# A change to a kernel

A Trainium2 kernel in raw Bass. Each change is traced through the code before it is run; then its result is given, and at the end why.

## The inputs

From the reference program:

~~~python
kernel_name = 'mk_prb_d1_jaxref_r8_4bef2e'
_drawn_inputs = setup_inputs
def setup_inputs(seed: int=0):
    np.random.seed(seed)
    _w = jnp.asarray
    def _L0_attn_setup():
        import jax, jax.numpy as jnp
        import numpy as np
        N_HEAD = 16
        HEAD_SIZE = 128
        EMBED = 128
        MULTI_HEAD_SIZE = HEAD_SIZE // N_HEAD
        B, S = (4, 256)
        key = jax.random.key(seed)
        k1, k2, k3, k4 = jax.random.split(key, 4)
        x = jax.random.normal(k1, (B, S, EMBED), dtype=jnp.float32)
        w_qkv = jax.random.normal(k2, (3 * HEAD_SIZE, EMBED), dtype=jnp.float32) * 0.02
        w_proj = jax.random.normal(k3, (EMBED, HEAD_SIZE), dtype=jnp.float32) * 0.02
        b_proj = jax.random.normal(k4, (EMBED,), dtype=jnp.float32) * 0.02
        return {'x': x, 'w_qkv': w_qkv, 'w_proj': w_proj, 'b_proj': b_proj}
    _L0_attn_in = _L0_attn_setup()
    def _L0_ffn_setup():
        import jax, jax.numpy as jnp
        import numpy as np
        D_IN, D_H, D_OUT = (128, 128, 128)
        D_MOE = 512
        N_EXPERTS = 8
        TOP_K = 2
        key = jax.random.key(seed)
        ks = jax.random.split(key, 10)
        s = lambda d: 1.0 / np.sqrt(d)
        x = jax.random.normal(ks[0], (2, 256, D_IN), dtype=jnp.float32)
        W_in = jax.random.normal(ks[1], (D_IN, D_H), dtype=jnp.float32) * s(D_IN)
        b_in = jnp.zeros((D_H,), jnp.float32)
        W_gate = jax.random.normal(ks[2], (D_H, N_EXPERTS), dtype=jnp.float32) * s(D_H)
        b_gate = jnp.zeros((N_EXPERTS,), jnp.float32)
        W1 = jax.random.normal(ks[3], (N_EXPERTS, D_H, D_MOE), dtype=jnp.float32) * s(D_H)
        b1 = jnp.zeros((N_EXPERTS, D_MOE), jnp.float32)
        W2 = jax.random.normal(ks[4], (N_EXPERTS, D_MOE, D_H), dtype=jnp.float32) * s(D_MOE)
        b2 = jnp.zeros((N_EXPERTS, D_H), jnp.float32)
        W_out = jax.random.normal(ks[5], (D_H, D_OUT), dtype=jnp.float32) * s(D_H)
        b_out = jnp.zeros((D_OUT,), jnp.float32)
        return {'x': x, 'W_in': W_in, 'b_in': b_in, 'W_gate': W_gate, 'b_gate': b_gate, 'W1': W1, 'b1': b1, 'W2': W2, 'b2': b2, 'W_out': W_out, 'b_out': b_out}
    _L0_ffn_in = _L0_ffn_setup()
    _d = {'L0_attn_x': _L0_attn_in['x'], 'L0_attn_w_qkv': _L0_attn_in['w_qkv'], 'L0_attn_w_proj': _L0_attn_in['w_proj'], 'L0_attn_b_proj': _L0_attn_in['b_proj'], 'L0_ffn_W_in': _L0_ffn_in['W_in'], 'L0_ffn_b_in': _L0_ffn_in['b_in'], 'L0_ffn_W_gate': _L0_ffn_in['W_gate'], 'L0_ffn_b_gate': _L0_ffn_in['b_gate'], 'L0_ffn_W1': _L0_ffn_in['W1'], 'L0_ffn_b1': _L0_ffn_in['b1'], 'L0_ffn_W2': _L0_ffn_in['W2'], 'L0_ffn_b2': _L0_ffn_in['b2'], 'L0_ffn_W_out': _L0_ffn_in['W_out'], 'L0_ffn_b_out': _L0_ffn_in['b_out']}
    _x0 = _d['L0_attn_x']
    _d['L0_attn_x'] = jax.random.normal(jax.random.fold_in(jax.random.key(seed), 1), (1, 2048, 128), dtype=_x0.dtype)
    del _x0
    return _d
def setup_inputs(seed=0):
    import zlib
    import numpy as np
    out = dict(_drawn_inputs(seed))
    spreads = {'L0_ffn_b_in': (0.0, 0.1),
     'L0_ffn_b_gate': (0.0, 0.1),
     'L0_ffn_b1': (0.0, 0.492),
     'L0_ffn_b2': (0.0, 0.356),
     'L0_ffn_b_out': (0.0, 0.1)}
    factors = {'L0_attn_w_qkv': 8.0, 'L0_attn_w_proj': 8.0, 'L0_attn_b_proj': 8.994}
    for name, (base, spread) in spreads.items():
        noise = np.random.default_rng([zlib.crc32(name.encode()), seed]).standard_normal(out[name].shape)
        drawn = base * np.exp(spread * noise) if base else spread * noise
        out[name] = jnp.asarray(drawn.astype(out[name].dtype))
    for name, factor in factors.items():
        out[name] = (out[name] * factor).astype(out[name].dtype)
    return out
~~~

## The kernel

This version passes the check below. Parts that the changes do not touch are left out, as marked.

~~~python
import concourse.bass as bass
from concourse import mybir
from contextlib import ExitStack
FP32 = mybir.dt.float32
FP32R = mybir.dt.float32r
I32 = mybir.dt.int32
ALU = mybir.AluOpType
ACT = mybir.ActivationFunctionType
AX = mybir.AxisListType
def attention_moe_kernel(nc, x, w_qkv, w_proj, b_proj, w_in, b_in, w_gate, b_gate,
                         w1, b1, w2, b2, w_out, b_out, out):
    P = 128
    S, D = x.shape[1], x.shape[2]
    NT = S // P
    NE, _, DM = w1.shape
    HC = DM // P
    BK = 512
    NR = S // BK
    TB = BK // P
    TOPK = 2
    SL = P
    MT = (TOPK * S + NE * (SL - 1)) // SL
    MS = MT + 1
    ER = 2 * DM + D + HC
    HW = D + NE
    HEADS = 16
    SCALE = 1.0 / float(D // HEADS) ** 0.5
    EPS = 1e-5
    LOWEST = -3.0e38
    GROUPS = [(0, 256), (256, 512), (768, 256), (1024, 512), (1536, 256), (1792, 256)]
    PRE = 3
    NG = len(GROUPS)
    SIZE = [n for _, n in GROUPS]
    CH = [BK // n for n in SIZE]
    STEPS = [NT // c for c in CH]
    FIRST = [sum(STEPS[:g]) for g in range(NG + 1)]
    TILES = [n // P for n in SIZE]
    PAIRS = [2 * t for t in TILES]
    FIRST_PAIR = [sum(PAIRS[:g]) for g in range(NG + 1)]
    ROUNDS = [t // 2 for t in TILES]
    FIRST_ROUND = [sum(ROUNDS[:g]) for g in range(NG + 1)]
    BASE_B = FIRST[PRE]
    LAST = FIRST[NG]
    PLAIN = FIRST[1]
    def group_of(i):
        return max(g for g in range(NG) if FIRST[g] <= i)
    def pairs_at(g, k):
        if g + 1 >= NG:
            return []
        n, room = PAIRS[g + 1], STEPS[g] - 3
        return [m for m in range(n) if 1 + (m * room) // n == k]
    def weighed_at(s):
        return [j for j in range(NT) if 5 + (13 * (j + 1)) // 8 == s]
    BLOCK_AT = {12: 0, 21: 1, 25: 2}
    ctx = ExitStack()
    with ctx:
        def sb(name, shape, dt=FP32):
            return ctx.enter_context(nc.sbuf_tensor(name, shape, dt))
        def sem(name):
            return ctx.enter_context(nc.semaphore(name))
        def raw(ap):
            return ap.bitcast(FP32)
        slots_in = nc.dram_tensor("slots_in", (MT * SL, D), FP32, kind="Internal").ap()
        slots_out = nc.dram_tensor("slots_out", (MT * SL, D), FP32, kind="Internal").ap()
        x_sb = sb("x_sb", [P, NT, D])
        xn = sb("xn", [P, NT, D])
        xn_hi = sb("xn_hi", [P, NT, D], FP32R)
        xn_lo = sb("xn_lo", [P, NT, D], FP32R)
        xnT_hi = sb("xnT_hi", [P, S], FP32R)
        xnT_lo = sb("xnT_lo", [P, S], FP32R)
        hl = sb("hl", [P, NT, HW])
        q_hi = sb("q_hi", [P, 2, BK], FP32R)
        q_lo = sb("q_lo", [P, 2, BK], FP32R)
        pf = sb("pf", [P, 3, BK])
        ph = sb("ph", [P, 3, BK], FP32R)
        pl = sb("pl", [P, 3, BK], FP32R)
        ut = sb("ut", [P, BK])
        o_sb = sb("o_sb", [P, 2, 2, D])
        wtab = sb("wtab", [P, NE, ER])
        wst = sb("wst", [P, 3, ER])
        mid = sb("mid", [P, 2, HC, SL])
        xg = sb("xg", [P, 4, D])
        xgT = sb("xgT", [P, 2, SL])
        y_sb = sb("y_sb", [P, 4, D])
        cT = sb("cT", [P, BK])
        ident = sb("ident", [P, HW])
        less0 = sb("less0", [P, P])
        tri = sb("tri", [P, P])
        ones = sb("ones", [P, P])
        w_raw = sb("w_raw", [P, 4, D])
        wdiff = sb("wdiff", [P, 3, D])
        w_in_raw = sb("w_in_raw", [P, D])
        b1_raw = sb("b1_raw", [NE * HC, P])
        winT = sb("winT", [P, D])
        mm_hi = sb("mm_hi", [P, D], FP32R)
        mm_lo = sb("mm_lo", [P, D], FP32R)
        hw_hi = sb("hw_hi", [P, HW], FP32R)
        hw_lo = sb("hw_lo", [P, HW], FP32R)
        wvT = sb("wvT", [P, D + 2])
        wpT = sb("wpT", [P, D])
        wo_sb = sb("wo_sb", [P, D])
        bsum = sb("bsum", [P, 2, D])
        bg_sb = sb("bg_sb", [P, NE])
        stats = sb("stats", [P, NT, 6])
        mv = sb("mv", [P, NT, 2])
        veps = sb("veps", [P, NT])
        std = sb("std", [P, NT])
        rstd = sb("rstd", [P, NT])
        newton = sb("newton", [P, NT])
        nmr = sb("nmr", [P, NT])
        part_max = sb("part_max", [P, 2, TB, 2])
        neg_max = sb("neg_max", [P, 2, TB])
        rinv = sb("rinv", [P, 2, 2])
        lg = sb("lg", [P, NT, NE])
        eq = sb("eq", [P, NT, NE])
        choice = sb("choice", [P, TOPK, NT, NE])
        slot_f = sb("slot_f", [P, TOPK, NT])
        both = sb("both", [P, NT, NE])
        desc = sb("desc", [P, NE])
        first_tile = sb("first_tile", [P, NE, NT])
        tot = sb("tot", [P, NE, NT])
        cum = sb("cum", [P, NE, NT])
        thr = sb("thr", [P, NT])
        over = sb("over", [P, NE, NT])
        tiles_e = sb("tiles_e", [P, NE])
        tiles_c = sb("tiles_c", [P, NE])
        tiles_x = sb("tiles_x", [P, NE])
        tile_no = sb("tile_no", [P, MS])
        cmp = sb("cmp", [P, MS, NE])
        texp_f = sb("texp_f", [P, MS])
        texp = sb("texp", [P, MS], I32)
        top1 = sb("top1", [P, NT])
        top2 = sb("top2", [P, NT])
        pick = sb("pick", [P, NT])
        gap = sb("gap", [P, NT])
        e2 = sb("e2", [P, NT])
        den = sb("den", [P, NT])
        gate1 = sb("gate1", [P, NT])
        gate2 = sb("gate2", [P, NT])
        slots = sb("slots", [P, TOPK, NT], I32)
        zero = wst[:, :, :].rearrange("p a n -> p (a n)")[:, 0:16 * D]
        z = wtab[:, 0:4, :].rearrange("p e n -> p (e n)")[:, 0:NT * TOPK * D].rearrange("p (j c d) -> p j c d", c=TOPK, d=D)
        ps = ctx.enter_context(nc.psum_tensor("ps", [P, 8, BK], FP32))
        MX, UB, MA, MB = 3, 5, 6, 7
        Z = {n: sem(n) for n in """
            qkv_loaded w_loaded b1_loaded wlate_loaded tab_loaded consts ones_ready zero_ready zeroed ln_link ln_std_in std_ready ln_bias_ready
            xn_ready xn_act_ready wdiff_ready wT_done wT_copied mm_lo_ready hw_done hw_hi_ready hw_lo_ready
            xT_done xT_hi xT_lo xnn_hi_ready xnn_lo_ready x_biased
            hl_done hl_ready route_link gap_ready e2_ready both_ready prefix_done prefix_read slots_ready experts_ready gates_ready
            scattered
            q_done q_hi_ready q_lo_ready max_done max_read neg_max_ready row_done row_ready
            st_done ph_done pf_done lo_done pv_done ut_copied out_done rinv_link o_ready proj_done x_added
            staged xgT_done xgT_ready l1_done mid_act_ready mid_dve_ready y_done y_ready
            z_weighed c_ready cT_done cT_copied wo_done moe_added stored
            """.split()}
        s_x = [sem(f"x_loaded{r}") for r in range(NR)]
        s_xg = [sem(f"xg_loaded{r}") for r in range(4)]
        s_y = [sem(f"y_stored{r}") for r in range(4)]
        s_z = [sem(f"z_loaded{j}") for j in range(NT)]
        def st_bank(i):
            return i % 3 if i < BASE_B else (i - BASE_B + 2) % 3
        def keys(i):
            g = group_of(i)
            k = i - FIRST[g]
            return [CH[g] * k + h for h in range(CH[g])]
        def cols(g, h):
            return slice(SIZE[g] * h, SIZE[g] * (h + 1))
        def pair_bank(g, m):
            return MX + 2 * (m % 2) if g == 0 else MX
        def hl_banks(r):
            b = 4 if r % 2 == 0 else 0
            return ps[:, b:b + 2, 0:2 * HW].rearrange("p b (j n) -> p b j n", n=HW)
        def y_bank(t):
            return UB if t % 2 == 0 else MB
        block = ctx.enter_context(nc.Block())
        @block.sync
        def _(sp):
            xv = x.rearrange("o (p j) e -> p (o j) e", p=P)
            for r in range(NR):
                sp.dma_start(x_sb[:, TB * r:TB * (r + 1), :], xv[:, TB * r:TB * (r + 1), :]).then_inc(s_x[r], 16)
            def rows(v, n):
                return v.rearrange("(a n) -> a n", a=1).to_broadcast([P, n])
            sp.dma_start(bsum[:, 0, :], rows(b_proj, D)).then_inc(Z["wlate_loaded"], 16)
            sp.dma_start(bsum[:, 1, :], rows(b_out, D)).then_inc(Z["wlate_loaded"], 16)
            sp.dma_start(wo_sb[:, :], w_out).then_inc(Z["wlate_loaded"], 16)
            RZ = MT * SL // P
            zv = slots_in.rearrange("(p r) d -> p (r d)", p=P)
            sp.wait_ge(Z["zero_ready"], 1)
            for a in range(0, RZ, 16):
                b = min(a + 16, RZ)
                sp.dma_start(zv[:, a * D:b * D], zero[:, 0:(b - a) * D]).then_inc(Z["zeroed"], 16)
            for e in range(NE):
                sp.dma_start(wtab[:, e, 0:DM], w1[e]).then_inc(Z["tab_loaded"], 16)
                sp.dma_start(wtab[:, e, DM:2 * DM].rearrange("p (c d) -> p c d", d=D),
                             w2[e].rearrange("(c p) d -> p c d", p=P)).then_inc(Z["tab_loaded"], 16)
            sp.dma_start(wtab[:, :, 2 * DM:2 * DM + D], b2.rearrange("(a e) d -> a e d", a=1).to_broadcast([P, NE, D])
                         ).then_inc(Z["tab_loaded"], 16)
            xg_src = slots_in.rearrange("(t p) d -> t p d", p=P)
            y_dst = slots_out.rearrange("(t p) d -> t p d", p=P)
            def load_xg(t):
                if t >= 4:
                    sp.wait_ge(Z["xgT_done"], t - 3)
                sp.dma_start(xg[:, t % 4, :], xg_src[t]).then_inc(s_xg[t % 4], 16)
            def store_y(t):
                sp.wait_ge(Z["y_ready"], t + 1)
                sp.dma_start(y_dst[t], y_sb[:, t % 4, :]).then_inc(s_y[t % 4], 16)
            sp.wait_ge(Z["scattered"], 16 * TOPK * NT)
            for t in range(4):
                load_xg(t)
            for t in range(MT):
                if t + 4 < MT:
                    load_xg(t + 4)
                store_y(t)
            ov = out.rearrange("o (p j) e -> p (o j) e", p=P)
            for r in range(NR):
                sp.wait_ge(Z["moe_added"], r + 1)
                sp.wait_ge(Z["x_added"], sum(q < BK * (r + 1) for q, _ in GROUPS))
                sp.dma_start(ov[:, TB * r:TB * (r + 1), :], x_sb[:, TB * r:TB * (r + 1), :]).then_inc(Z["stored"], 16)
            sp.wait_ge(Z["stored"], 16 * NR)
# ... lines 220 to 262 left out
            def load_experts(first, n):
                _, values = nc.values_load_multi_w_load_instructions(
                    texp[0:1, first:first + n], engines=[pool.engine], min_val=0, max_val=NE - 1,
                    skip_runtime_bounds_check_because="a count of experts that is clamped to the last one")
                experts.update({first + k: v for k, v in enumerate(values)})
            def stage(t):
                if t >= 3:
                    pool.wait_ge(Z["y_ready"], t - 2)
                pool.tensor_copy(wst[:, t % 3, :], wtab[:, bass.ds(experts[t], 1), :].rearrange("p a n -> p (a n)")
                                 ).then_inc(Z["staged"], 1)
            pool.wait_ge(Z["zeroed"], 16 * 3)
            pool.wait_ge(Z["slots_ready"], 1)
            def scatter(j):
                for c in range(TOPK):
                    pool.indirect_dma_start(out=slots_in, out_offset=bass.IndirectOffsetOnAxis(ap=slots[:, c, j:j + 1], axis=0),
                                            in_=hl[:, j, 0:D], in_offset=None).then_inc(Z["scattered"], 16)
# ... lines 279 to 301 left out
        def _(act):
# ... lines 303 to 310 left out
            def ln_sqrt(h):
                at = slice(NT // 2 * h, NT // 2 * (h + 1))
                act.wait_ge(Z["ln_std_in"], h + 1)
                act.activation(std[:, at], veps[:, at], ACT.Sqrt).then_inc(Z["std_ready"], 1)
# ... lines 315 to 320 left out
            def normalise(r):
                for j in range(TB * r + 2, TB * (r + 1)):
                    act.activation(xn[:, j, 1:D], x_sb[:, j, 1:D], ACT.Identity, bias=nmr[:, j:j + 1],
                                   scale=rstd[:, j:j + 1]).then_inc(Z["xn_act_ready"], 1)
            def xT_high(r):
                act.wait_ge(Z["xT_done"], r + 1)
                act.activation(xnT_hi[:, BK * r:BK * (r + 1)], ps[:, r, :], ACT.Copy).then_inc(Z["xT_hi"], 1)
            def hl_copy(r):
                act.wait_ge(Z["hl_done"], r + 1)
                act.activation(hl[:, TB * r:TB * (r + 1), :].rearrange("p (b j) n -> p b j n", b=2), hl_banks(r),
                               ACT.Copy).then_inc(Z["hl_ready"], 1)
# ... lines 332 to 348 left out
            def q_high(g):
                act.wait_ge(Z["q_done"], g + 1)
                act.activation(q_hi[:, g % 2, 0:SIZE[g]], ps[:, MA, 0:SIZE[g]], ACT.Copy).then_inc(Z["q_hi_ready"], 1)
            def row(g):
                act.wait_ge(Z["row_done"], g + 1)
                act.activation(q_hi[0:1, g % 2, 0:SIZE[g]], ps[0:1, MA, 0:SIZE[g]], ACT.Copy).then_inc(Z["row_ready"], 1)
# ... lines 355 to 361 left out
            def step(i):
                act.wait_ge(Z["st_done"], i + 1)
                if i >= 3:
                    act.wait_ge(Z["pv_done"], i - 2)
                if i >= PLAIN:
                    act.activation(ph[:, i % 3, :], ps[:, st_bank(i), :], ACT.Exp).then_inc(Z["ph_done"], 1)
                act.activation(pf[:, i % 3, :], ps[:, st_bank(i), :], ACT.Exp).then_inc(Z["pf_done"], 1)
            def copy_u(g):
                n = SIZE[g]
                act.wait_ge(Z["pv_done"], FIRST[g + 1])
                if g >= 1:
                    act.wait_ge(Z["out_done"], FIRST_ROUND[g])
                act.activation(ut[:, 0:n].rearrange("e (p j) -> e j p", j=NT),
                               ps[:, UB, 0:n].rearrange("e (j p) -> e j p", j=NT), ACT.Copy).then_inc(Z["ut_copied"], 1)
            def beside(g, k):
                if k == 0 and g + 1 < NG:
                    q_high(g + 1)
                if k == 1 and g not in (0, PRE):
                    copy_u(g - 1)
                if k == STEPS[g] - 2 and g + 1 < NG:
                    row(g + 1)
            for g in range(PRE):
                for k in range(STEPS[g]):
                    step(FIRST[g] + k)
# ... lines 386 to 389 left out
            def xgT_copy(t):
                act.wait_ge(Z["xgT_done"], t + 1)
                if t >= 2:
                    act.wait_ge(Z["l1_done"], 2 * (t - 1))
                act.activation(xgT[:, t % 2, :], ps[:, 4, 0:SL], ACT.Copy).then_inc(Z["xgT_ready"], 1)
            def mid_relu(t):
                act.wait_ge(Z["l1_done"], 2 * t + 1)
                if t >= 2:
                    act.wait_ge(Z["y_done"], t - 1)
                for c in range(2):
                    last = act.activation(mid[:, t % 2, c, :], ps[:, 2 * (t % 2), SL * c:SL * (c + 1)], ACT.Relu,
                                          bias=wst[:, t % 3, 2 * DM + D + c:2 * DM + D + c + 1])
                last.then_inc(Z["mid_act_ready"], 1)
            xgT_copy(0)
            copy_u(PRE - 1)
            xgT_copy(1)
            mid_relu(0)
# ... lines 407 to 413 left out
            def weigh(j):
                act.wait_ge(s_z[j], 32)
                act.activation(z[:, j, 0, :], z[:, j, 0, :], ACT.Copy, scale=gate1[:, j:j + 1]).then_inc(Z["z_weighed"], 1)
            def cT_copy(b):
                act.wait_ge(Z["cT_done"], b + 1)
                if b >= 1:
                    act.wait_ge(Z["wo_done"], b)
                act.activation(cT[:, :], ps[:, MX, :], ACT.Copy).then_inc(Z["cT_copied"], 1)
            act.wait_ge(Z["gates_ready"], 1)
            for g in range(PRE, NG):
                for k in range(STEPS[g]):
                    s = FIRST[g] + k - BASE_B
# ... lines 426 to 435 left out
        def _(dve):
            count = {"ln": 0, "route": 0, "rinv": 0}
            def link(key, inst):
                count[key] += 1
                s = Z[key + "_link"]
                inst.then_inc(s, 1)
                dve.wait_ge(s, count[key])
            dve.memset(ones[:, :], 1.0).then_inc(Z["ones_ready"], 1)
            dve.memset(zero, 0.0).then_inc(Z["zero_ready"], 1)
            def ln_stats(r):
                dve.wait_ge(s_x[r], 16)
                for j in range(TB * r, TB * (r + 1)):
                    dve.bn_stats(stats[:, j, :], x_sb[:, j, :]).then_inc(Z["ln_link"], 1)
                    count["ln"] += 1
            def ln_aggregate(h):
                dve.wait_ge(Z["ln_link"], count["ln"])
                for j in range(NT // 2 * h, NT // 2 * (h + 1)):
                    last = dve.bn_aggr(mv[:, j, :], stats[:, j, :])
                at = slice(NT // 2 * h, NT // 2 * (h + 1))
                link("ln", last)
                link("ln", dve.tensor_scalar(veps[:, at], mv[:, at, 1], EPS, None, ALU.add))
                dve.tensor_scalar(newton[:, at], veps[:, at], -0.5, None, ALU.mult).then_inc(Z["ln_std_in"], 1)
            def ln_scale(h):
                at = slice(NT // 2 * h, NT // 2 * (h + 1))
                dve.wait_ge(Z["std_ready"], h + 1)
                link("ln", dve.reciprocal(rstd[:, at], std[:, at]))
                link("ln", dve.tensor_tensor(nmr[:, at], rstd[:, at], rstd[:, at], ALU.mult))
                link("ln", dve.tensor_tensor(newton[:, at], newton[:, at], nmr[:, at], ALU.mult))
                link("ln", dve.scalar_tensor_tensor(out=rstd[:, at], in0=newton[:, at], scalar=1.5, in1=rstd[:, at],
                                                    op0=ALU.add, op1=ALU.mult))
                dve.scalar_tensor_tensor(out=nmr[:, at], in0=mv[:, at, 0], scalar=-1.0, in1=rstd[:, at],
                                         op0=ALU.mult, op1=ALU.mult).then_inc(Z["ln_bias_ready"], 1)
            def normalise(r):
                for j in range(TB * r, TB * r + 2):
                    dve.tensor_scalar(xn[:, j, 1:D], x_sb[:, j, 1:D], mv[:, j, 0:1], rstd[:, j:j + 1],
                                      ALU.subtract, ALU.mult).then_inc(Z["xn_ready"], 1)
            def xT_low(r):
                at = slice(BK * r, BK * (r + 1))
                dve.wait_ge(Z["xT_hi"], r + 1)
                dve.tensor_tensor(xnT_lo[:, at], ps[:, r, :], raw(xnT_hi[:, at]), ALU.subtract).then_inc(Z["xT_lo"], 1)
            ln_stats(0)
            ln_stats(1)
            ln_aggregate(0)
            ln_stats(2)
            ln_scale(0)
            dve.wait_ge(Z["consts"], 2)
            normalise(0)
            ln_stats(3)
            ln_aggregate(1)
            normalise(1)
            ln_scale(1)
            dve.wait_ge(Z["wT_copied"], 4)
            dve.scalar_tensor_tensor(out=mm_lo[:, :], in0=ps[:, MA, D:2 * D], scalar=SCALE, in1=raw(mm_hi[:, :]),
                                     op0=ALU.mult, op1=ALU.subtract).then_inc(Z["mm_lo_ready"], 1)
            dve.wait_ge(Z["hw_hi_ready"], 1)
            dve.tensor_tensor(hw_lo[:, :], ps[:, UB, 0:HW], raw(hw_hi[:, :]), ALU.subtract).then_inc(Z["hw_lo_ready"], 1)
            normalise(2)
            normalise(3)
            for r in range(NR):
                xT_low(r)
            def q_low(g):
                dve.wait_ge(Z["q_hi_ready"], g + 1)
                dve.tensor_tensor(q_lo[:, g % 2, 0:SIZE[g]], ps[:, MA, 0:SIZE[g]], raw(q_hi[:, g % 2, 0:SIZE[g]]),
                                  ALU.subtract).then_inc(Z["q_lo_ready"], 1)
            def pair_max(g, m):
                b = pair_bank(g, m)
                dve.wait_ge(Z["max_done"], FIRST_PAIR[g] + m + 1)
                dve.tensor_reduce(part_max[:, g % 2, m // 2, m % 2:m % 2 + 1], ps[:, b:b + 2, :], AX.XY,
                                  ALU.max).then_inc(Z["max_read"], 1)
            def row_max(g):
                dve.wait_ge(Z["max_read"], FIRST_PAIR[g + 1])
                dve.tensor_reduce(neg_max[:, g % 2, 0:TILES[g]], part_max[:, g % 2, 0:TILES[g], :], AX.X, ALU.max,
                                  negate=True).then_inc(Z["neg_max_ready"], 1)
            def low(i):
                dve.wait_ge(Z["pf_done"], i + 1)
                dve.tensor_tensor(pl[:, i % 3, :], pf[:, i % 3, :], raw(ph[:, i % 3, :]), ALU.subtract).then_inc(Z["lo_done"], 1)
            def scale_out(g, r):
                n = FIRST_ROUND[g] + r
                at = ps[:, MA, 0:2 * (D + 2)].rearrange("q (k d) -> q k d", d=D + 2)
                dve.wait_ge(Z["out_done"], n + 1)
                link("rinv", dve.reciprocal(rinv[:, n % 2, :], at[:, :, D]))
                if n >= 2:
                    dve.wait_ge(Z["proj_done"], n - 1)
                dve.tensor_tensor(o_sb[:, n % 2, :, :], at[:, :, 0:D], rinv[:, n % 2, :].unsqueeze(2).to_broadcast([P, 2, D]),
                                  ALU.mult).then_inc(Z["o_ready"], 1)
            def add_out(g):
                first = GROUPS[g][0] // P
                at = x_sb[:, first:first + TILES[g], :]
                dve.wait_ge(Z["proj_done"], FIRST_ROUND[g + 1])
                if g == 0:
                    dve.wait_ge(Z["x_biased"], 1 + NT)
                return dve.tensor_tensor(at, ps[:, MB, 0:SIZE[g]].rearrange("p (j e) -> p j e", e=D), at, ALU.add)
            every = (slice(None),) * 3
            def bc_e(t):
                return t[:, :].unsqueeze(2).to_broadcast([P, NT, NE])
            def pick_first(c):
                link("route", dve.tensor_tensor(eq[every], eq[every], desc[:, :].unsqueeze(1).to_broadcast([P, NT, NE]), ALU.mult))
                link("route", dve.tensor_reduce(pick[:, :], eq[every], AX.X, ALU.max))
                return dve.tensor_tensor(choice[:, c, :, :], eq[every], bc_e(pick), ALU.is_equal)
            def route_first():
                dve.wait_ge(Z["hl_ready"], NR)
                dve.wait_ge(Z["b1_loaded"], 16 * 2)
                link("route", dve.tensor_tensor(lg[every], hl[:, :, D:HW], bg_sb[:, :].unsqueeze(1).to_broadcast([P, NT, NE]), ALU.add))
                link("route", dve.tensor_reduce(top1[:, :], lg[every], AX.X, ALU.max))
                link("route", dve.tensor_tensor(eq[every], lg[every], bc_e(top1), ALU.is_equal))
                link("route", pick_first(0))
            def route_second():
                link("route", dve.scalar_tensor_tensor(out=lg[every], in0=choice[:, 0, :, :], scalar=LOWEST, in1=lg[every],
                                                       op0=ALU.mult, op1=ALU.add))
                link("route", dve.tensor_reduce(top2[:, :], lg[every], AX.X, ALU.max))
                link("route", dve.tensor_tensor(eq[every], lg[every], bc_e(top2), ALU.is_equal))
                dve.tensor_tensor(gap[:, :], top2[:, :], top1[:, :], ALU.subtract).then_inc(Z["gap_ready"], 1)
                link("route", pick_first(1))
                dve.tensor_tensor(both[every], choice[:, 0, :, :], choice[:, 1, :, :], ALU.add).then_inc(Z["both_ready"], 1)
            def route_slots():
                dve.wait_ge(Z["prefix_done"], 1)
                below, total = [ps[:, MB, P * k:P * (k + 1)].rearrange("p (j e) -> p j e", e=NE) for k in (1, 2)]
                flat = "p e j -> p (e j)"
                link("route", dve.tensor_copy(tot[every], total.rearrange("p j e -> p e j")))
                link("route", dve.tensor_tensor_scan(cum[every].rearrange(flat), first_tile[every].rearrange(flat),
                                                     tot[every].rearrange(flat), 0.0, ALU.mult, ALU.add))
                link("route", dve.tensor_tensor(over[every], cum[:, :, NT - 1:NT].to_broadcast([P, NE, NT]),
                                                thr[:, :].unsqueeze(1).to_broadcast([P, NE, NT]), ALU.is_gt))
                dve.tensor_tensor(cum[every], cum[every], tot[every], ALU.subtract)
                link("route", dve.tensor_reduce(tiles_e[:, :], over[every], AX.X, ALU.add))
                link("route", dve.tensor_tensor_scan(tiles_c[:, :], ones[:, 0:NE], tiles_e[:, :], 0.0, ALU.mult, ALU.add))
                link("route", dve.tensor_tensor(tiles_x[:, :], tiles_c[:, :], tiles_e[:, :], ALU.subtract))
                link("route", dve.scalar_tensor_tensor(out=cum[every], in0=tiles_x[:, :].unsqueeze(2).to_broadcast([P, NE, NT]),
                                                       scalar=float(SL), in1=cum[every], op0=ALU.mult, op1=ALU.add))
                dve.tensor_tensor(lg[every], below, cum[every].rearrange("p e j -> p j e"), ALU.add).then_inc(Z["prefix_read"], 1)
                dve.wait_ge(Z["prefix_read"], 1)
                link("route", dve.tensor_tensor(choice[:, :, :, :], choice[:, :, :, :],
                                                lg[every].unsqueeze(1).to_broadcast([P, TOPK, NT, NE]), ALU.mult))
                link("route", dve.tensor_reduce(slot_f[:, :, :], choice[:, :, :, :], AX.X, ALU.add))
                dve.tensor_copy(slots[:, :, :], slot_f[:, :, :]).then_inc(Z["slots_ready"], 1)
            def route_experts():
                link("route", dve.tensor_tensor(cmp[every], tile_no[:, :].unsqueeze(2).to_broadcast([P, MS, NE]),
                                                tiles_c[:, :].unsqueeze(1).to_broadcast([P, MS, NE]), ALU.is_ge))
                link("route", dve.tensor_reduce(texp_f[:, :], cmp[every], AX.X, ALU.add))
                dve.tensor_scalar(texp[:, :], texp_f[:, :], float(NE - 1), None, ALU.min).then_inc(Z["experts_ready"], 1)
            def route_gates():
                dve.wait_ge(Z["e2_ready"], 1)
                link("route", dve.tensor_scalar(den[:, :], e2[:, :], 1.0, None, ALU.add))
                link("route", dve.reciprocal(gate1[:, :], den[:, :]))
                dve.tensor_tensor(gate2[:, :], e2[:, :], gate1[:, :], ALU.mult).then_inc(Z["gates_ready"], 1)
            q_low(0)
            for m in range(PAIRS[0]):
                pair_max(0, m)
            row_max(0)
            dve.wait_ge(Z["consts"], 14)
            route_first()
            route_second()
            def tail(g, k):
                if k in (2, 4) and (k - 2) // 2 < ROUNDS[g - 1]:
                    scale_out(g - 1, (k - 2) // 2)
                if k == 1 + 2 * ROUNDS[g - 1]:
                    add_out(g - 1).then_inc(Z["x_added"], 1)
            for g in range(PRE):
                for k in range(STEPS[g]):
                    for m in pairs_at(g, k):
                        pair_max(g + 1, m)
                    if k == STEPS[g] - 3:
                        row_max(g + 1)
                    if g > 0:
                        low(FIRST[g] + k)
                    if k == 0:
                        q_low(g + 1)
                    if g > 0:
                        tail(g, k)
                    if g == 0 and k == 1:
                        route_slots()
                    if g == 1 and k == 0:
                        route_experts()
                    if g == 1 and k == 1:
                        route_gates()
            def mid_relu(t):
                dve.wait_ge(Z["l1_done"], 2 * t + 2)
                if t >= 2:
                    dve.wait_ge(Z["y_done"], t - 1)
                for c in range(2, HC):
                    last = dve.tensor_scalar(mid[:, t % 2, c, :], ps[:, 2 * (t % 2) + 1, SL * (c - 2):SL * (c - 1)],
                                             wst[:, t % 3, 2 * DM + D + c:2 * DM + D + c + 1], 0.0, ALU.add, ALU.max)
                last.then_inc(Z["mid_dve_ready"], 1)
            def y_add(t):
                dve.wait_ge(Z["y_done"], t + 1)
                if t >= 4:
                    dve.wait_ge(s_y[t % 4], 16 * (t // 4))
                dve.tensor_tensor(y_sb[:, t % 4, :], ps[:, y_bank(t), 0:D], wst[:, t % 3, 2 * DM:2 * DM + D],
                                  ALU.add).then_inc(Z["y_ready"], 1)
            mid_relu(0)
            for t in range(MT):
                if t + 1 < MT:
                    mid_relu(t + 1)
                if t == 1:
                    for r in range(ROUNDS[PRE - 1]):
                        scale_out(PRE - 1, r)
                    add_out(PRE - 1).then_inc(Z["x_added"], 1)
                y_add(t)
            def combine(j):
                dve.wait_ge(Z["z_weighed"], j + 1)
                dve.scalar_tensor_tensor(out=z[:, j, 0, :], in0=z[:, j, 1, :], scalar=gate2[:, j:j + 1],
                                         in1=z[:, j, 0, :], op0=ALU.mult, op1=ALU.add).then_inc(Z["c_ready"], 1)
            def moe_add(b):
                at = x_sb[:, TB * b:TB * (b + 1), :]
                dve.wait_ge(Z["wo_done"], b + 1)
                dve.wait_ge(Z["x_added"], min(NG - 1, sum(q < BK * (b + 1) for q, _ in GROUPS)))
                dve.tensor_tensor(at, ps[:, MX + 1, :].rearrange("p (j e) -> p j e", e=D), at, ALU.add).then_inc(Z["moe_added"], 1)
            for g in range(PRE, NG):
                for k in range(STEPS[g]):
                    i = FIRST[g] + k
                    s = i - BASE_B
                    for m in pairs_at(g, k):
                        pair_max(g + 1, m)
                    if k == STEPS[g] - 3 and g + 1 < NG:
                        row_max(g + 1)
                    low(i)
                    if k == 0 and g + 1 < NG:
                        q_low(g + 1)
                    if g > PRE:
                        tail(g, k)
                    for j in weighed_at(s):
                        combine(j)
                    if s - 1 in BLOCK_AT:
                        moe_add(BLOCK_AT[s - 1])
            moe_add(NR - 1)
            for r in range(ROUNDS[NG - 1]):
                scale_out(NG - 1, r)
            dve.wait_ge(Z["moe_added"], NR)
            add_out(NG - 1).then_inc(Z["x_added"], 1)
        @block.tensor
        def _(pe):
            def product(dst, lhs, rhs, start=True, stop=True):
                (lh, ll), (rh, rl) = lhs, rhs
                pe.matmul(dst, lh, rh, start=start, stop=False)
                pe.matmul(dst, ll, rh, start=False, stop=False)
                return pe.matmul(dst, lh, rl, start=False, stop=stop)
            pe.wait_ge(Z["ones_ready"], 1)
            def keep_warm(n, b=0):
                for k in range(n):
                    pe.matmul(ps[:, b, 0:P], ones[:, :], ones[:, :], start=True, stop=True)
            keep_warm(14)
            pe.wait_ge(Z["consts"], 8)
            pe.wait_ge(Z["wdiff_ready"], 1)
            pe.matmul(ps[:, MA, D:2 * D], wdiff[:, 0, :], wdiff[:, 1, :], start=True, stop=True)
            pe.transpose(ps[:, MA, 2 * D:3 * D], wdiff[:, 2, :], ident[:, 0:P])
            pe.wait_ge(Z["w_loaded"], 16 * 4)
            pe.matmul(ps[:, MA, 0:D], w_in_raw[:, :], less0[:, :], start=True, stop=True)
            pe.transpose(ps[:, MA, 3 * D:4 * D], w_raw[:, 3, :], ident[:, 0:P]).then_inc(Z["wT_done"], 1)
            pe.wait_ge(Z["b1_loaded"], 16 * 2)
            pe.transpose(ps[:, MB, 0:NE * HC], b1_raw[:, :], ident[0:NE * HC, 0:NE * HC])
            pe.wait_ge(Z["wT_copied"], 1)
            pe.matmul(ps[:, UB, 0:HW], winT[:, :], ident[:, :], start=True, stop=True).then_inc(Z["hw_done"], 1)
            def xn_transpose(r):
                pe.wait_ge(Z["xn_ready"], 2 * (r + 1))
                pe.wait_ge(Z["xn_act_ready"], 2 * (r + 1))
                for j in range(TB):
                    last = pe.transpose(ps[:, r, P * j:P * (j + 1)], xn[:, TB * r + j, :], ident[:, 0:P])
                last.then_inc(Z["xT_done"], 1)
            def project_in(r):
                pe.wait_ge(Z["xT_lo"], max(r + 1, 2))
                if r >= 2:
                    pe.wait_ge(Z["hl_ready"], r - 1)
                for j in range(TB * r, TB * (r + 1)):
                    at = slice(P * j, P * (j + 1))
                    dst = hl_banks(r)[:, j % TB // 2, j % 2, :]
                    pe.matmul(dst, xnT_hi[:, at], hw_hi[:, :], start=True, stop=False)
                    pe.matmul(dst, xnT_hi[:, at], hw_lo[:, :], start=False, stop=False)
                    last = pe.matmul(dst, xnT_lo[:, at], hw_hi[:, :], start=False, stop=True)
                last.then_inc(Z["hl_done"], 1)
            def q_project(g):
                n = SIZE[g]
                p0 = GROUPS[g][0] // NT
                xq = [t[:, :].rearrange("e (j p) -> e j p", p=P)[:, :, p0:p0 + n // NT] for t in (xnT_hi, xnT_lo)]
                at = ps[:, MA, 0:n].rearrange("e (j p) -> e j p", j=NT)
                product(at, (mm_hi[:, :], mm_lo[:, :]), xq).then_inc(Z["q_done"], 1)
            def pair(g, m):
                t, half = m // 2, m % 2
                n = FIRST_PAIR[g] + m
                if g == 0 and n >= 2:
                    pe.wait_ge(Z["max_read"], n - 1)
                elif g > 0:
                    pe.wait_ge(Z["max_read"], n)
                for b in range(2):
                    at = BK * (2 * half + b)
                    last = pe.matmul(ps[:, pair_bank(g, m) + b, :], q_hi[:, g % 2, P * t:P * (t + 1)], xnT_hi[:, at:at + BK],
                                     start=True, stop=True)
                last.then_inc(Z["max_done"], 1)
            def max_row(g):
                pe.wait_ge(Z["neg_max_ready"], g + 1)
                for t in range(TILES[g]):
                    last = pe.transpose(ps[:, MA, P * t:P * (t + 1)], neg_max[:, g % 2, t:t + 1].to_broadcast([P, P]), ident[:, 0:P])
                last.then_inc(Z["row_done"], 1)
            keep_warm(12)
            xn_transpose(0)
            keep_warm(4, 4)
            xn_transpose(1)
            pe.wait_ge(Z["hw_lo_ready"], 1)
            keep_warm(4, 4)
            project_in(0)
            xn_transpose(2)
            project_in(1)
            xn_transpose(3)
            pe.wait_ge(Z["mm_lo_ready"], 1)
            pe.wait_ge(Z["xT_lo"], NR)
            q_project(0)
            project_in(2)
            project_in(3)
            pe.wait_ge(Z["q_hi_ready"], 1)
            pe.wait_ge(Z["hl_ready"], 3)
            for m in range(PAIRS[0]):
                if m == 1:
                    pe.wait_ge(Z["q_lo_ready"], 1)
                pair(0, m)
            pe.wait_ge(Z["hl_ready"], NR)
            max_row(0)
            def scores(i):
                g = group_of(i)
                if i == FIRST[g]:
                    pe.wait_ge(Z["row_ready"], g + 1)
                    pe.wait_ge(Z["q_lo_ready"], g + 1)
                base = 0 if i < BASE_B else BASE_B
                if i >= base + 3:
                    pe.wait_ge(Z["pf_done"], i - 2)
                q = q_hi[:, g % 2, 0:SIZE[g]], q_lo[:, g % 2, 0:SIZE[g]]
                for h, c in enumerate(keys(i)):
                    at = slice(P * c, P * (c + 1))
                    last = product(ps[:, st_bank(i), cols(g, h)], (xnT_hi[:, at], xnT_lo[:, at]), q)
                last.then_inc(Z["st_done"], 1)
            def values(i):
                g = group_of(i)
                first, final = i == FIRST[g], i == FIRST[g + 1] - 1
                dst = ps[:, UB, 0:SIZE[g]]
                if first and g == PRE:
                    pe.wait_ge(Z["y_ready"], MT)
                elif first and g > 0:
                    pe.wait_ge(Z["ut_copied"], g)
                if g == 0:
                    pe.wait_ge(Z["pf_done"], i + 1)
                    for h, c in enumerate(keys(i)):
                        last = pe.matmul(dst, xn[:, c, :], pf[:, i % 3, cols(g, h)], start=(first and h == 0),
                                         stop=(final and h == CH[g] - 1))
                    last.then_inc(Z["pv_done"], 1)
                    return
                pe.wait_ge(Z["ph_done"], i - PLAIN + 1)
                if g == 1:
                    pe.wait_ge(Z["xnn_lo_ready"], keys(i)[-1] // TB + 1)
                for h, c in enumerate(keys(i)):
                    pe.matmul(dst, xn_hi[:, c, :], ph[:, i % 3, cols(g, h)], start=(first and h == 0), stop=False)
                    pe.matmul(dst, xn_lo[:, c, :], ph[:, i % 3, cols(g, h)], start=False, stop=False)
                pe.wait_ge(Z["lo_done"], i - PLAIN + 1)
                for h, c in enumerate(keys(i)):
                    last = pe.matmul(dst, xn_hi[:, c, :], pl[:, i % 3, cols(g, h)], start=False,
                                     stop=(final and h == CH[g] - 1))
                last.then_inc(Z["pv_done"], 1)
            def out_rows(g, r):
                n = FIRST_ROUND[g] + r
                pe.wait_ge(Z["ut_copied"], g + 1)
                if n >= 1:
                    pe.wait_ge(Z["o_ready"], n)
                if g == PRE - 1:
                    pe.wait_ge(Z["row_ready"], PRE + 1)
                else:
                    pe.wait_ge(Z["q_lo_ready"], min(NG, g + 3))
                for k in range(2):
                    at = P * (2 * r + k)
                    last = pe.matmul(ps[:, MA, (D + 2) * k:(D + 2) * (k + 1)], ut[:, at:at + P], wvT[:, :], start=True, stop=True)
                last.then_inc(Z["out_done"], 1)
            def project(g, r):
                n = FIRST_ROUND[g] + r
                pe.wait_ge(Z["o_ready"], n + 1)
                if r == 0:
                    pe.wait_ge(Z["x_added"], g)
                    if g == 0:
                        pe.wait_ge(Z["prefix_read"], 1)
                    if g == PRE:
                        pe.wait_ge(Z["y_ready"], MT)
                for k in range(2):
                    at = P * (2 * r + k)
                    last = pe.matmul(ps[:, MB, at:at + P], o_sb[:, n % 2, k, :], wpT[:, :], start=True, stop=True)
                last.then_inc(Z["proj_done"], 1)
            def prefix():
                pe.wait_ge(Z["both_ready"], 1)
                pe.wait_ge(Z["wT_copied"], 5)
                flat = both[:, :, :].rearrange("p j e -> p (j e)")
                pe.matmul(ps[:, MB, P:2 * P], tri[:, :], flat, start=True, stop=True)
                pe.matmul(ps[:, MB, 2 * P:3 * P], ones[:, :], flat, start=True, stop=True).then_inc(Z["prefix_done"], 1)
            def beside(g, k):
                if k == 0 and g + 1 < NG:
                    n = FIRST_ROUND[g] if g == PRE else FIRST_ROUND[max(g - 1, 0)]
                    if n > 0:
                        pe.wait_ge(Z["o_ready"], n)
                    q_project(g + 1)
                for m in pairs_at(g, k):
                    if m == 0:
                        pe.wait_ge(Z["q_hi_ready"], g + 2)
                    if g > PRE:
                        pe.wait_ge(Z["moe_added"], 1)
                    pair(g + 1, m)
# ... lines 834 to 837 left out
            def after(g, k):
                for r in range(ROUNDS[g - 1]):
                    if k == 2 + 2 * r:
                        out_rows(g - 1, r)
                    if k == 3 + 2 * r:
                        project(g - 1, r)
            for g in range(PRE):
                for k in range(STEPS[g]):
                    i = FIRST[g] + k
# ... lines 847 to 854 left out
            def xg_transpose(t):
                pe.wait_ge(s_xg[t % 4], 16 * (t // 4 + 1))
                if t == 0:
                    pe.wait_ge(Z["max_read"], FIRST_PAIR[PRE + 1])
                else:
                    pe.wait_ge(Z["xgT_ready"], t)
                pe.transpose(ps[:, 4, 0:SL], xg[:, t % 4, :], ident[:, 0:P]).then_inc(Z["xgT_done"], 1)
# ... lines 862 to 874 left out
            def layer2(t):
                pe.wait_ge(Z["mid_act_ready"], t + 1)
                pe.wait_ge(Z["mid_dve_ready"], t + 1)
                if t == 0:
                    pe.wait_ge(Z["ut_copied"], PRE)
                elif t == 1:
                    pe.wait_ge(Z["x_added"], PRE)
                else:
                    pe.wait_ge(Z["y_ready"], t - 1)
# ... lines 884 to 892 left out
            for t in range(MT):
# ... lines 894 to 901 left out
                if t == 0:
                    for r in range(ROUNDS[PRE - 1]):
                        out_rows(PRE - 1, r)
                if t == 1:
                    for r in range(ROUNDS[PRE - 1]):
                        project(PRE - 1, r)
                layer2(t)
            def moe_transpose(b):
                pe.wait_ge(Z["c_ready"], TB * (b + 1))
                if b == 0:
                    pe.wait_ge(Z["max_read"], FIRST_PAIR[PRE + 2])
                else:
                    pe.wait_ge(Z["max_read"], FIRST_PAIR[NG])
                for j in range(TB):
                    last = pe.transpose(ps[:, MX, P * j:P * (j + 1)], z[:, TB * b + j, 0, :], ident[:, 0:P])
                last.then_inc(Z["cT_done"], 1)
            def moe_project(b):
                pe.wait_ge(Z["cT_copied"], b + 1)
                if b >= 1:
                    pe.wait_ge(Z["moe_added"], b)
                for j in range(TB):
                    last = pe.matmul(ps[:, MX + 1, P * j:P * (j + 1)], cT[:, P * j:P * (j + 1)], wo_sb[:, :], start=True, stop=True)
                last.then_inc(Z["wo_done"], 1)
            for g in range(PRE, NG):
                for k in range(STEPS[g]):
                    i = FIRST[g] + k
# ... lines 928 to 938 left out
                    if s >= 2:
                        values(i - 2)
                    if g > PRE:
                        after(g, k)
            values(LAST - 2)
# ... lines 944 to 949 left out
_INS = ['L0_attn_x', 'L0_attn_w_qkv', 'L0_attn_w_proj', 'L0_attn_b_proj', 'L0_ffn_W_in', 'L0_ffn_b_in',
        'L0_ffn_W_gate', 'L0_ffn_b_gate', 'L0_ffn_W1', 'L0_ffn_b1', 'L0_ffn_W2', 'L0_ffn_b2', 'L0_ffn_W_out',
        'L0_ffn_b_out']
_OUTS = [((1, 2048, 128), 'float32')]
def kernel(**inputs):
# ... lines 955 to 960 left out
    for name in _INS:
        a = _np.ascontiguousarray(inputs[name])
        arrays[f"in_{name}_dram"] = a
        args.append(nc.dram_tensor(f"in_{name}_dram", a.shape, _mybir.dt.from_np(a.dtype), kind="ExternalInput").ap())
    for i, (shape, dtype) in enumerate(_OUTS):
        dt = _mybir.dt.from_np(_np.dtype(dtype))
        args.append(nc.dram_tensor(f"out_{i}_dram", shape, dt, kind="ExternalOutput").ap())
# ... lines 968 to 971 left out
~~~

## The check

Each version is built for the chip and then run in the instruction-level simulator with its race detector on. The run must end, and the outputs must be finite and agree with the reference within bounds. A version can fail by a data race, a semaphore race, a deadlock, NaN or inf, wrong values, a read of memory that it has not written, or a refusal by the build. The simulator fills memory that was never written with NaN and refuses most reads of bytes that still belong to an earlier tile. The race detector takes semaphore waits and drains, with what follows from them, as order. Queue order serves between TensorE's matmuls and transposes, except in the row-tile case below; on another engine it does not order a compute instruction's write after an earlier compute instruction's read, whatever the distance. It also counts as data races, when nothing orders them, two engines on one PSUM bank and 32-partition quadrant, reads included; two matmuls from different row tiles of one tiling mode into one bank and quadrant; and two Pool instructions in which different Q7 cores both read or both write the same 16 partitions, the cores being counted from each operand's start partition. A wait on an engine's compute instruction covers its earlier compute instructions. Most reads of SBUF or PSUM bytes last written under another tensor's name are refused, padding included.

## Change 1, to the kernel above

~~~diff
--- before.py
+++ after.py
@@ -27,8 +27,8 @@
     SCALE = 1.0 / float(D // HEADS) ** 0.5
     EPS = 1e-5
     LOWEST = -3.0e38
-    GROUPS = [(0, 256), (256, 512), (768, 256), (1024, 512), (1536, 256), (1792, 256)]
-    PRE = 3
+    GROUPS = [(0, 512), (512, 512), (1024, 512), (1536, 256), (1792, 256)]
+    PRE = 2
     NG = len(GROUPS)
     SIZE = [n for _, n in GROUPS]
     CH = [BK // n for n in SIZE]
~~~

### Trace

1. The single hunk alters `GROUPS` and `PRE`. `SIZE` becomes 512,512,512,256,256, `CH` 1,1,1,2,2, `STEPS` 16,16,16,8,8, `FIRST` 0,16,32,48,56,64. `PAIRS` becomes 8,8,8,4,4 with `FIRST_PAIR` 0,8,16,24,28,32; `ROUNDS` 2,2,2,1,1 with `FIRST_ROUND` 0,2,4,6,7,8. `BASE_B` is 32 again and `PLAIN` goes from 8 to 16. The queues of SP, ACT, DVE and PE are touched: banks 0-7, `q_hi`, `pf`, `ut`, `o_sb`, and the counts on `x_added`, `row_ready`, `q_lo_ready`, `max_read`.

2. Do shapes hold for a 512-wide first group? `q_hi`, `pf`, `ut` and a bank are all `BK` wide; `part_max` has `TB`=4 tiles, and `TILES[0]`=4. Matmul outputs are 512 fp32, one bank, the limit in the Trainium skill's PSUM page. Queries 0, 512, 1024, 1536, 1792 tile 2048 exactly, and `p0` = 0, 32, 64, 96, 112 with widths 32,32,32,16,16. No space grows.

3. Initial pairs: `pair(0, m)` now runs m=0..7 over banks 3,4 and 5,6. Bank 6 holds `q_project(0)`; m=1 waits `q_lo_ready` 1. m=2 waits `max_read` 1, m=7 waits 6, each freeing the banks being reused. `row_max(0)` waits 8 and `max_row(0)` then writes four tiles in MA.

4. Pairs inside groups: for g=0, `pairs_at` gives k=1,2,4,5,7,9,10,12, and `row_max(1)` comes at 13. g=1 gives the same k. g=2 gives 1,4,7,10 and g=3 gives 1,2,3,4, each before `STEPS[g] - 3`. Each `pair` waits `max_read` n in banks 3,4.

5. Could `route_slots` at g=0, k=1 block the pairs? DVE first does `pair_max(1, 0)`, then waits `prefix_done`. PE at k=2 needs only `max_read` 9 for m=1, already given. The call to `prefix` is left out; spacing the pairs wider asks no earlier DVE work than before for k up to 2.

6. Exponential buffers: `step(16)` writes `pf[:, 1, :]` after `pv_done` 14, so `values(13)` is done. `ph_done` and `lo_done` both begin at i=16 and are awaited as `i - PLAIN + 1`, 1 at i=16 and 48 at i=63. `low` runs only for g>0, agreeing. At i=19, `pv_done` 17 implies `lo_done` 1, which protects `pf` and `pl`.

7. UB: `values(15)` raises `pv_done` to 16, `copy_u(0)` waits for that, and `values(16)` waits `ut_copied` 1. `copy_u(1)` is skipped inside group 2 by `g not in (0, PRE)` and issued once as `copy_u(PRE - 1)`; it waits `pv_done` 32 and `out_done` 2, so `ut` is free.

8. MA in group 1: `q_project(2)` at k=0 follows `row_ready` 2, taken by `scores(16)` if that precedes it; `beside` is partly left out. Otherwise, is the row read covered? `q_high(2)` follows `row(1)` on ACT, but that orders only ACT. The call order is not printed; g=1 is no different here from the old one. `out_rows(0, 0)` at k=2 waits `q_lo_ready` 3, given by `q_low(2)` at DVE k=0. `out_rows(0, 1)` waits `o_ready` 1. `neg_max_ready` 3 comes from DVE at k=13, after the wait-linked `scale_out` reads at k=2,4, so `max_row(2)` cannot overlap them. `out_rows(1, r)` takes the `PRE - 1` branch and waits `row_ready` 3.

9. MB is the new clash candidate: group 0 output now spans columns 0..511, and the prefix uses 128..383. `project(0, 0)` waits `prefix_read` 1, whose increment is on the last DVE read of `below`, with `total` read earlier. `add_out(0)` at k=5 waits `proj_done` 2. `project(1, 0)` waits `x_added` 1; `layer2(1)` waits `x_added` 2, which `add_out(1)` at t=1 supplies before `y_add(1)`. `layer2(0)` uses UB, so no cycle.

10. Ring reuse by parity: `q_high(2)` overwrites `q_hi[:, 0]`, and `q_done` 3 follows `scores(15)` on PE. `part_max[:, 0]` is rewritten by `pair_max(2, 0)` after `max_done` 17, downstream of `row_ready` 1. `o_sb` for n=2 waits `proj_done` 1; `rinv` for n=2 is behind `out_done` 3, itself behind `o_ready` 2.

11. Phase B keeps group sizes, `BASE_B`, `FIRST_ROUND[PRE]`=4 and `FIRST_PAIR[PRE + 1]`=24. `out_rows(2, 0)` waits `q_lo_ready` min(5,5)=5, met by `q_low(4)` at g=3, k=0. `moe_add` waits `x_added` 1,2,3,4; block 2 at s=26 follows `add_out(2)` at s=21. Stores wait 1,2,3,5, and `add_out(4)` supplies 5 after `moe_added` 4.

12. Gates and experts move to i=16,17; `e2` and Pool code are left out. `add_out(0)` at k=5 needs `x_biased` 17, later than both. `values` at g=1 still waits `xnn_lo_ready` 1..4.

13. Nothing printed breaks. The riskiest new access is the four-tile write of MB by `project(0, r)` over the prefix columns, closed by `pe.wait_ge(Z["prefix_read"], 1)`. The forecast is a pass, with remaining doubt in the unprinted call sites.

Verdict before the run: it passes the check (chance of passing: 87 in 100).

### Result

The version deadlocked.

~~~text
DeadlockException: Deadlock detected!
simulate(): machine quiescent with 6 timeline(s) still parked — deadlock:
  Core 0: DVE waits for PE, PE waits for DVE.
  Core 0: DVE is stuck at I-1801 (TensorTensor, kernel.py:623): y_done (Sem165) is 0 and must be >= 1. PE I-2780 (Matmult, kernel.py:885) would add 1, but comes 7 instructions after I-2771, where PE is stuck; 38 more instructions would add to it.
  Core 0: PE is stuck at I-2771 (EventSemaphore, just before kernel.py:801): o_ready (Sem156) is 2 and must be >= 3. DVE I-1810 (TensorTensor, kernel.py:519) would add 1, but comes 6 instructions after I-1801, where DVE is stuck; 5 more instructions would add to it.
  Core 0: SP is stuck at I-88 (DMACopy, kernel.py:206): y_ready (Sem166) is 0 and must be >= 1. DVE I-1801 (TensorTensor, kernel.py:623) would add 1, but DVE is stuck at it; 38 more instructions would add to it.
  Core 0: ACT is stuck at I-1093 (EventSemaphore, just before kernel.py:394): xgT_done (Sem160) is 3 and must be >= 4. PE I-2783 (Matmult, kernel.py:861) would add 1, but comes 9 instructions after I-2771, where PE is stuck; 35 more instructions would add to it.
  Core 0: PL is stuck at I-4000 (FusedRegOps, just before kernel.py:271): y_ready (Sem166) is 0 and must be >= 1. DVE I-1801 (TensorTensor, kernel.py:623) would add 1, but DVE is stuck at it; 38 more instructions would add to it.
~~~

## Trying a fix

PE is parked on `o_ready` 3 (it is 2) and DVE in `y_add(0)` on `y_done` 1 (it is 0); SP and Pool wait for `y_ready` 1, ACT for `xgT_done` 4 (it is 3), all behind that pair. `PRE = 2` with a 512-wide group makes `ROUNDS[PRE - 1]` 2. At t=0 PE calls `out_rows(1, 0)` and `out_rows(1, 1)`; the latter has n=3 and needs `scale_out(1, 0)`. DVE issues that at t=1, after `y_add(0)`, which needs PE's `layer2(0)`, behind the parked wait. The old group had one round. This repair keeps the wait, since both rounds write the same MA columns, and lets `layer2(0)` go first. Moving later rounds into PE's t=1 block matches the existing DVE order. `after` and `tail` already alternate rounds.

~~~diff
--- before.py
+++ after.py
@@ -901,8 +901,9 @@
                     scores(BASE_B)
                 if t == 0:
-                    for r in range(ROUNDS[PRE - 1]):
-                        out_rows(PRE - 1, r)
+                    out_rows(PRE - 1, 0)
                 if t == 1:
                     for r in range(ROUNDS[PRE - 1]):
+                        if r > 0:
+                            out_rows(PRE - 1, r)
                         project(PRE - 1, r)
                 layer2(t)
~~~

`layer2(0)` now releases `y_add(0)`. At t=1 `scale_out(1, 0)` gives `o_ready` 3, `out_rows(1, 1)` gives `out_done` 4, and `scale_out(1, 1)` gives `o_ready` 4; both projections precede `add_out(1)` and `layer2(1)`. `ut` stays until `copy_u(2)` has `out_done` 4, and `q_project(3)` waits `o_ready` 4. No count changes. The remaining risk is a hidden fault in the expert or later phase, whose group shapes are unchanged. Chance of passing: 88 in 100.

The patched version passed the check.

The pass confirms that PE's order around `layer2(0)` was the fault; the patched version was not run on a chip. It cures it: `out_rows(1, 1)` keeps its wait and `scale_out(1, 0)` can now be reached. Given up is the issue of that round ahead of `layer2(0)`. DVE's order at t = 0 is another place to mend. Both group widths and `PRE` stay as changed.

## Why change 1 failed

The deciding rule is the code's own semaphore counts on in-order streams: an increment that a wait needs must not be issued behind something that the waiting engine has yet to do.

Before the change, `out_rows(2, 0)` was the only round at t = 0. Its n = 3 was met by group 1's two rounds plus group 0's one.

A chip would hang too: the debugging page of the Trainium skill lists unsatisfiable semaphore waits as a cause.

The trace in hindsight. Step 8 went wrong. For `out_rows(1, r)` it recorded only the `row_ready` 3 wait and passed over `if n >= 1: pe.wait_ge(Z["o_ready"], n)`, which it had counted for `out_rows(0, 1)`. Step 1 had written `ROUNDS` as 2 for group 1, yet no step ran the t = 0 loop for r = 1.

Step 9 then declared "so no cycle" from the `x_added` wait and the choice of bank in `layer2`, without setting DVE's t = 0 order beside PE's, though both are printed. Step 13's "Nothing printed breaks" is therefore false. The patched version changes just that order on PE.

Step 8 also calls the `scale_out` reads wait-linked. Only the reciprocal is linked. The conclusion holds because the later `neg_max_ready` increment covers earlier DVE work.

To carry over. When a changed table raises a loop's trip count from one to two, run the second trip on both engines: find who increments each semaphore it waits on, and whether that increment is issued after something the waiting engine has yet to do.
